# A change to a kernel

A Trainium2 kernel in raw Bass for eight cores. Each change is traced through the code before it is run; then its result is given, and at the end why.

## The inputs

From the reference program:

~~~python
kernel_name = 'mk_adj_preln_d4_adj_r2_6d0a5b'
~~~

The reference program's inputs, by name, type and shape, before any split over the cores:

~~~text
x: float32 [16, 512, 128]
adj: float32 [512, 512]
L0_gnn_W1: float32 [256, 128]
L0_gnn_b1: float32 [256]
L0_gnn_g1: float32 [256]
L0_gnn_be1: float32 [256]
L0_gnn_W2: float32 [128, 256]
L0_gnn_b2: float32 [128]
L0_gnn_g2: float32 [128]
L0_gnn_be2: float32 [128]
L1_gnn_Wg0: float32 [128, 128]
L1_gnn_bg0: float32 [128]
L1_gnn_Wg1: float32 [128, 128]
L1_gnn_bg1: float32 [128]
L1_gnn_Wih: float32 [4, 512, 128]
L1_gnn_Whh: float32 [4, 512, 128]
L1_gnn_bih: float32 [4, 512]
L1_gnn_bhh: float32 [4, 512]
L2_gnn_w1_loop: float32 [128, 128]
L2_gnn_w1_neigh: float32 [128, 128]
L2_gnn_b1: float32 [128]
L2_gnn_w2_loop: float32 [128, 128]
L2_gnn_w2_neigh: float32 [128, 128]
L2_gnn_b2: float32 [128]
L3_gnn_Wc: float32 [128, 128]
L3_gnn_bc: float32 [128]
L3_gnn_g1: float32 [128]
L3_gnn_be1: float32 [128]
L3_gnn_Wq: float32 [128, 128]
L3_gnn_Wk: float32 [128, 128]
L3_gnn_Wv: float32 [128, 128]
L3_gnn_Wo: float32 [128, 128]
L3_gnn_bo: float32 [128]
L3_gnn_g2: float32 [128]
L3_gnn_be2: float32 [128]
L3_gnn_W1: float32 [128, 256]
L3_gnn_b1: float32 [256]
L3_gnn_W2: float32 [256, 128]
L3_gnn_b2: float32 [128]
L3_gnn_g3: float32 [128]
L3_gnn_be3: float32 [128]
~~~

## The kernel

This version passes the check below. Parts that the changes do not touch are left out, as marked.

~~~python
import concourse.bass as bass
from concourse import mybir
from contextlib import ExitStack
P = 128
F32 = mybir.dt.float32
F32R = mybir.dt.float32r
ALU = mybir.AluOpType
ACT = mybir.ActivationFunctionType
X_AXIS = mybir.AxisListType.X
CORES = 8
GRAPHS, NODES, D = 16, 512, 128
OWN = GRAPHS // CORES
NT = NODES // P
HID = 256
# ... lines 15 to 21 stand in the diff
    COLS[_name] = (sum(n for _, n in COLS.values()), _n)
NCOLS = sum(n for _, n in COLS.values())
ROWS = ["L1_bg0", "L1_bg1", "L3_bc", "L3_g1", "L3_be1", "L3_bo", "L3_g2", "L3_be2", "L3_b2", "L3_g3", "L3_be3"]
RANK1 = 3
RANK1_ROWS = ROWS[:3]
BLOCKS = {}
for _name, _n in (("ident", 1), ("L0_W1", 2), ("L0_W2", 2),
# ... lines 29 to 31 left out
    BLOCKS[_name] = (sum(n for _, n in BLOCKS.values()), _n)
NBLOCKS = sum(n for _, n in BLOCKS.values())
EARLY_BLOCKS = 5
PAIRS = GRAPHS // 2
LN_TILES = [2 * NT] * PAIRS + [NT] * (4 * OWN) + [1] * (NT * OWN) + [NT] * OWN
LN_AT = [sum(LN_TILES[:j]) for j in range(len(LN_TILES))]
LN_L1, LN_L2, LN_L3 = PAIRS, PAIRS + OWN, PAIRS + 2 * OWN
LN_X1, LN_X2, LN_OUT = PAIRS + 3 * OWN, PAIRS + 4 * OWN, PAIRS + (4 + NT) * OWN
SECOND = list(range(OWN, GRAPHS)) + list(range(OWN))
S_SLOT, RMAX_SLOT, PA_SLOT = 2, 6, 10
CELLS = [(p, s) for p in range(1, 5) for s in range(p)]
GATES = [(0, 2, 3) if s == 0 else (0, 2, 1, 3) for _, s in CELLS]
LOADS = [(0, (gate,)) for gate in GATES[0]]
for _n in range(1, len(CELLS)):
    LOADS += [(_n, (0, 2)), (_n, (3,) if CELLS[_n][1] == 0 else (1, 3))]
# ... lines 47 to 58 stand in the diff
STACK = len(PRODUCTS) * HD
UNSTACKED = 4
PT_TURNS = 4
KEPT_BY_DVE = [q for q in range(TURNS) if q % 2 == 1]
def build(nc, d, out):
    with ExitStack() as ctx:
        v, a, g, t = nc.vector, nc.scalar, nc.gpsimd, nc.tensor
        def sb(name, shape, dt=F32, where=ctx):
            return where.enter_context(nc.sbuf_tensor(name, shape, dt))
        def sem(name):
            return ctx.enter_context(nc.semaphore(name))
        PS = ctx.enter_context(nc.psum_tensor("PS", [P, 8, NODES], F32))
        def bank(i):
            return PS[:, i, :]
        def bank_tiles(i):
            return PS[:, i, :].rearrange("p (t d) -> p t d", t=NT)
        W = sb("W", [P, NBLOCKS, P])
# ... lines 76 to 78 left out
        ones = sb("ones", [P, P])
        MHALF = sb("MHALF", [P, 2 * NT])
        X = sb("X", [P, OWN, NT, D])
        adjT = sb("adjT", [P, NT, NODES])
# ... lines 83 to 86 left out
        ST = sb("ST", [P, sum(LN_TILES), 6])
        MV = sb("MV", [P, sum(LN_TILES), 2])
        VE = sb("VE", [P, sum(LN_TILES)])
        NMEAN = sb("NMEAN", [P, sum(LN_TILES)])
        RSTD = sb("RSTD", [P, sum(LN_TILES)])
        NBIAS = sb("NBIAS", [P, sum(LN_TILES)])
        bst = sb("bst", [P, 3, GRAPHS, 6])
# ... lines 94 to 97 left out
        tiny = sb("tiny", [P, 64])
        rs_row = sb("rs_row", [RANK1, NODES])
        sign = sb("sign", [RANK1, RANK1])
        bias_rows = sb("bias_rows", [RANK1, len(RANK1_ROWS), D], F32R)
        one_rows = sb("one_rows", [2, P], F32R)
        c11 = sb("c11", [1, 4])
        NS = sb("NS", [P, NT])
# ... lines 105 to 110 stand in the diff
        hn = sb("hn", [P, 2, NT, D])
# ... lines 112 to 120 stand in the diff
            XR = sb("XR", [P, GRAPHS - OWN, NT, D], where=region)
            H1 = sb("H1", [P, 2, GRAPHS, NODES], where=region)
        with ExitStack() as region:
            hr = sb("hr", [P, 2, 2, NODES], where=region)
# ... lines 125 to 133 left out
        with ExitStack() as late:
# ... lines 135 to 141 left out
            GA = sb("GA", [P, OWN, 4, NODES], where=late)
            CC = sb("CC", [P, OWN, NODES], where=late)
            HB = sb("HB", [P, OWN, NODES], where=late)
            IG = sb("IG", [P, OWN, NODES], where=late)
            FC = sb("FC", [P, OWN, NODES], where=late)
            TC = sb("TC", [P, OWN, NODES], where=late)
            XW = sb("XW", [P, OWN, NODES], where=late)
        vT = sb("vT", [P, OWN, NT, D])
        SM = sb("SM", [P, 3, 2, NODES])
        MN = sb("MN", [P, 3, 2])
        SUM = sb("SUM", [P, TILES, HEADS])
        RS = sb("RS", [P, TILES, HEADS])
        PT = sb("PT", [P, PT_TURNS, 2, NODES])
# ... lines 155 to 178 left out
        ident = W[:, 0, :]
# ... lines 180 to 185 left out
        def row(name):
            return ROW[:, ROWS.index(name), :]
        def row4(name):
            return row(name).unsqueeze(1).to_broadcast([P, NT, D])
        def tiles(ap):
# ... lines 191 to 193 left out
        adj_in, adjT_in, w_ident, w_early, w_late, vec_in, row_in = (
            sem(n) for n in ("adj_in", "adjT_in", "w_ident", "w_early", "w_late", "vec_in", "row_in"))
        x_in = [sem(f"x_in{j}") for j in range(PAIRS)]
        const_ok, dve_step = sem("const_ok"), sem("dve_step")
        ln_stats, ln_moments, ln_var, ln_rstd, ln_scale, ln_bias = (sem(f"ln_{n}") for n in ("stats", "moments", "var", "rstd", "scale", "bias"))
        setup_sums, rowsum_ok, rs_ok, deg_ok, dinv_ok, dinvB_ok, mat_hi, mat_lo = (
            sem(n) for n in ("setup_sums", "rowsum_ok", "rs_ok", "deg_ok", "dinv_ok", "dinvB_ok", "mat_hi", "mat_lo"))
# ... lines 201 to 208 stand in the diff
            sem(f"a_{n}") for n in ("norm", "hi", "lo", "agg", "agg_kept", "h", "h_kept", "bn1_stats"))
        bn_var, bn_rstd, bn_affine = (sem(f"bn_{n}") for n in ("var", "rstd", "affine"))
        hr_ok, y_ok, bn2_stats, yaff_ok = (sem(f"b_{n}") for n in ("hr", "y", "bn2_stats", "yaff"))
        adj_lo = sem("adj_lo")
        mask_ok, rank1_ok = sem("mask_ok"), sem("rank1_ok")
        own_norm, own_hi, own_lo, own_agg, own_kept, rows_T, x_ok = (
            sem(f"own_{n}") for n in ("norm", "hi", "lo", "agg", "kept", "rows_T", "x"))
        g_w0, g_h1h, g_h1l, g_agg1, g_kept1, g_w1, hf_ok = (
            sem(f"g_{n}") for n in ("w0", "h1h", "h1l", "agg1", "kept1", "w1", "hf"))
        l_gate, l_act, l_c, l_tc, l_h, l_win = (
            [sem(f"l_{n}{k}") for k in range(OWN)] for n in ("gate", "act", "c", "tc", "h", "win"))
        f_hT, f_hF, f_half, f_c1, f_h1, f_z, f_zh, f_zl, f_c2, f_o = (
            sem(f"f_{n}") for n in ("hT", "hF", "half", "c1", "h1", "z", "zh", "zl", "c2", "o"))
        p_xp, p_xpF, p_wc, p_mul, p_x1, p_t, p_x1F, p_proj, p_hi, p_lo, p_v, p_vc = (
            sem(f"p_{n}") for n in ("xp", "xpF", "wc", "mul", "x1", "t", "x1F", "proj", "hi", "lo", "v", "vc"))
        at_s, at_m, at_e, at_t, at_pd, at_pa, at_pv, at_rb, at_rt, at_rf, at_o, q_wo, q_z, q_aff, q_mul, q_x2 = (
            sem(f"at_{n}") for n in ("s", "m", "e", "t", "pd", "pa", "pv", "rb", "rt", "rf", "o", "wo", "z", "aff", "mul", "x2"))
        q_last = sem("q_last")
        x1b_ok, x2b_ok, xb_ok = sem("x1b_ok"), sem("x2b_ok"), sem("xb_ok")
        m_t, m_xF, m_w1, m_g, m_w2, m_out, stored = (
            sem(f"m_{n}") for n in ("t", "xF", "w1", "g", "w2", "out", "stored"))
# ... lines 230 to 234 left out
        def dve_moments(dve, j, src):
# ... lines 236 to 245 left out
            v.tensor_scalar(NMEAN[:, at], MV[:, at, 0], -1.0, None, ALU.mult).then_inc(ln_var, 1)
# ... lines 247 to 249 left out
        def pool_scales(pool, j):
            pool.wait_ge(ln_rstd, j + 1)
            if j < PAIRS:
                both = ln_of(RSTD, j).rearrange("p (b t) -> p b t", b=2)
                g.tensor_tensor(both, both, dinv.unsqueeze(1).to_broadcast([P, 2, NT]), ALU.mult).then_inc(ln_scale, 1)
                pool.wait_ge(ln_scale, j + 1)
            g.tensor_tensor(ln_of(NBIAS, j), ln_of(NMEAN, j), ln_of(RSTD, j), ALU.mult).then_inc(ln_bias, 1)
# ... lines 257 to 259 left out
        def act_norm_relu(act, j, first, b, dst):
            act.wait_ge(ln_bias, j + 1)
            for i in range(NT):
                last = a.activation(dst[:, i, :], x_rows(b)[:, i, :], ACT.Relu, bias=ln_of(NBIAS, j, first + i), scale=ln_of(RSTD, j, first + i))
                if j >= PAIRS and i % 2 == 1:
                    last.then_inc(own_norm, 1)
            return last
# ... lines 267 to 284 left out
        EIG = (6, 7)
        def eig_src(s):
            return PA if s % 2 == 0 else PB
        def eig_dst(s):
            return PB if s % 2 == 0 else PA
# ... lines 290 to 293 left out
        def act_kept(n):
            return sum(x in BLOCKS_BY_ACT for x in range(n))
        def wait_kept(eng, n):
            if act_kept(n):
                eng.wait_ge(e_act, act_kept(n))
            if n - act_kept(n):
                eng.wait_ge(e_dve, n - act_kept(n))
        def pe_half(pe, n, half):
            s, r = n // NT, n % NT
            if half == 0:
                if n == 0:
                    pe.wait_ge(pa_ok, 1)
                elif r == 0:
                    wait_kept(pe, n)
                elif r >= 2:
                    if n - 2 in BLOCKS_BY_ACT:
                        pe.wait_ge(e_act, act_kept(n - 1))
                    else:
                        pe.wait_ge(e_dve, n - 1 - act_kept(n - 1))
                elif s in NORMED:
                    pe.wait_ge(e_total, NORMED.index(s) + 1)
            for m in (2 * half, 2 * half + 1):
                last = t.matmul(bank(EIG[n % 2]), eig_src(s)[:, m, r * P:(r + 1) * P], eig_src(s)[:, m, :], start=m == 0, stop=m == NT - 1)
            if half == 1:
                last.then_inc(e_done, 1)
# ... lines 319 to 321 left out
        def pe_blocks(pe, blocks):
            for n in range(*blocks):
                pe_block(pe, n)
        def pe_norm(pe, s):
            pe.wait_ge(e_trace, NORMED.index(s) + 1)
            wait_kept(pe, NT * s)
            t.matmul(bank(EIG[1])[:, 0:NT], ones[:], trace_parts, start=True, stop=True).then_inc(e_sum, 1)
        def act_block(act, n):
            s, r = n // NT, n % NT
# ... lines 331 to 337 stand in the diff
                    act_block(act, n)
        def dve_trace(dve, s):
            wait_kept(dve, NT * s)
            for m in range(NT):
                last = v.scalar_tensor_tensor(trace_rows[:, m, :], eig_src(s)[:, m, m * P:(m + 1) * P].bitcast(F32), 1.0, ident,
                                              ALU.mult, ALU.mult, accum_out=trace_parts[:, m:m + 1])
            last.then_inc(e_trace, 1)
        def dve_scale(dve, s):
            i = NORMED.index(s)
            dve.wait_ge(e_sum, i + 1)
            v.reduce_sum(trace, bank(EIG[1])[:, 0:NT], X_AXIS).then_inc(e_total, 1)
            dve.wait_ge(e_total, i + 1)
            v.reciprocal(inv_trace, trace).then_inc(e_scale, 1)
            dve.wait_ge(e_scale, 2 * i + 1)
            v.scalar_tensor_tensor(norm_scale, inv_trace, 512.0, inv_trace, ALU.mult, ALU.mult).then_inc(e_scale, 1)
        def dve_block(dve, n):
            s, r = n // NT, n % NT
# ... lines 355 to 363 stand in the diff
        def dve_blocks(dve, blocks):
            for n in range(*blocks):
                if n not in BLOCKS_BY_ACT:
                    dve_block(dve, n)
        def probs_kept(eng, turns):
            by_dve = sum(q < turns for q in KEPT_BY_DVE)
            if turns:
# ... lines 371 to 380 stand in the diff
                def x_load(j):
                    sp.dma_start(X[:] if j == 0 else XR[:, 2 * j - OWN:2 * j - OWN + 2], d["x"][:, 2 * j:2 * j + 2]).then_inc(x_in[j], 16)
                sp.dma_start(adjT[:], d["adjT"]).then_inc(adjT_in, 16)
# ... lines 384 to 394 left out
                sp.wait_ge(nd_ok, 1)
# ... lines 396 to 409 left out
            def _(act):
                def load_table(func):
                    a.activation(unused[:, tables[0]:tables[0] + 1], ones[:, 0:1], func)
                    tables[0] += 1
                tables = [0]
                def setup():
                    act.wait_ge(adjT_in, 16)
                    for m in range(NT):
                        a.activation(matH[:, m, :], adjT[:, m, :], ACT.Copy).then_inc(mat_hi, 1)
                def normalize(b):
# ... lines 420 to 422 left out
                    act_norm_relu(act, b // 2, NT * (b % 2), b, hn[:, b % 2]).then_inc(norm_ok, 1)
                def row_bounds(m):
                    act.wait_ge(s_ok, m + 1)
                    a.activation(PA[:, m, :], PB[:, m, :].bitcast(F32), ACT.Abs, accum_out=rabs[:, m:m + 1]).then_inc(rabs_ok, 1)
                def scaled(m):
                    act.wait_ge(rshift_ok, 1)
                    a.activation(PA[:, m, :], PB[:, m, :].bitcast(F32), ACT.Copy, scale=rshift).then_inc(pa_scaled, 1)
                def first_pass():
                    for b in range(4):
                        normalize(b)
                        if b == 1:
                            act.wait_ge(setup_sums, 3)
                            a.activation(rs_row[:], PS[0:RANK1, 6, :], ACT.Copy).then_inc(rs_ok, 1)
# ... lines 436 to 447 left out
                def second_pass():
# ... lines 449 to 458 left out
                    for k in range(OWN):
                        a.activation(yaff[:, k, :], bank(4 + k), ACT.Identity, bias=AFF[:, 5:6], scale=AFF[:, 4:5]).then_inc(yaff_ok, 1)
                    act_block(act, E_BN2[0] + 2)
                def layer1():
# ... lines 463 to 465 left out
                    for k in range(OWN):
                        act.wait_ge(own_agg, k + 1)
                        a.activation(aggS[:, k, :], bank(3 * k + 1), ACT.Copy).then_inc(own_kept, 1)
# ... lines 469 to 474 left out
                    for k in range(OWN):
                        act.wait_ge(g_agg1, k + 1)
                        a.activation(aggS[:, k, :], bank(3 * k), ACT.Copy).then_inc(g_kept1, 1)
# ... lines 478 to 480 left out
                def gates(k, n, js):
                    p, s = CELLS[n]
                    width = NODES // p
                    for j in js:
                        gate = GATES[n][j]
                        act.wait_ge(l_gate[k], sum(len(x) for x in GATES[:n]) + j + 1)
                        a.activation(GA[:, k, gate, 0:width], gate_bank(k, n, gate), ACT.Tanh if gate == 2 else ACT.Sigmoid,
# ... lines 488 to 502 left out
                def layer2():
                    for k in range(OWN):
                        act_block(act, E_LN2[0] + 2 * k)
                        act_norm_relu(act, LN_L2 + k, 0, k, hn[:, k])
                    for k in range(OWN):
                        act.wait_ge(f_hT, k + 1)
                        a.activation(hF[:, k, :], bank(3 * k), ACT.Copy).then_inc(f_hF, 1)
                    for k in range(OWN):
                        act.wait_ge(own_agg, OWN + k + 1)
                        a.activation(aggS[:, k, :], bank(3 * k + 1), ACT.Copy).then_inc(own_kept, 1)
                    act_block(act, E_LN2[0] + NT)
# ... lines 514 to 516 left out
                    act_block(act, E_LN2[0] + NT + 2)
                    for k in range(OWN):
                        act.wait_ge(f_z, k + 1)
                        a.activation(flat(zH[:, k]), bank(3 * k), ACT.Copy).then_inc(f_zh, 1)
                    act_block(act, E_LN2[0] + 2 * NT)
                    for k in range(OWN):
                        act.wait_ge(f_c2, k + 1)
# ... lines 524 to 531 stand in the diff
                        a.activation(hF[:, k, :], bank(4 * k), ACT.Copy, scale=two_over[:]).then_inc(p_xpF, 1)
                    x1_kept(0)
                    projections_kept(0)
                    load_table(ACT.Exp)
# ... lines 536 to 539 left out
                def x1_kept(k):
                    act.wait_ge(p_t, k + 1)
                    a.activation(h1F[:, k, :], bank(4 * k + 2), ACT.Copy).then_inc(p_x1F, 1)
                def projections_kept(k):
                    for part in range(2):
                        act.wait_ge(p_proj, 2 * k + part + 1)
                        a.activation(qk[:, k, part, 0, :], bank(4 * k + (3, 0)[part]), ACT.Copy).then_inc(p_hi, 1)
                    act.wait_ge(p_v, k + 1)
                    a.activation(vT[:, k], bank_tiles(4 * k + 1), ACT.Copy).then_inc(p_vc, 1)
                def exps(q):
                    for h in range(2):
                        n = 2 * q + h
                        act.wait_ge(at_m, n + 1)
                        a.activation(SM[:, q % 3, h, :], SM[:, q % 3, h, :], ACT.Exp, bias=MN[:, q % 3, h:h + 1], scale=-1.0,
                                     accum_out=SUM[:, q // 2, n % HEADS:n % HEADS + 1]).then_inc(at_e, 1)
                def sums_kept(tile):
# ... lines 556 to 558 left out
                    a.activation(RF[:, tile % 2, :], bank(6 + tile % 2)[:, P:2 * P], ACT.Copy).then_inc(at_rf, 1)
                def attention():
                    for q in range(TURNS):
# ... lines 562 to 565 left out
                        for h in range(1 if q in KEPT_BY_DVE else 2):
                            act.wait_ge(at_t, 2 * q + h + 1)
                            a.activation(PT[:, q % PT_TURNS, h, :], bank(4 + h), ACT.Copy).then_inc(at_pa, 1)
                        if q + 2 < TURNS:
                            exps(q + 2)
                def feedforward():
                    for k in range(OWN):
                        act.wait_ge(m_t, k + 1)
                        a.activation(hF[:, k, :], bank(ff_bank(k, 0)), ACT.Copy).then_inc(m_xF, 1)
# ... lines 575 to 589 left out
            def _(pool):
                def low_part(b):
# ... lines 592 to 595 left out
                    g.tensor_tensor(hnL[:, b % 2], hn[:, b % 2], hnH[:, b % 2].bitcast(F32), ALU.subtract).then_inc(lo_ok, 1)
                def x2_shifted(i):
# ... lines 598 to 601 left out
                    g.tensor_tensor(x2b[:, i // NT, i % NT, :], x1[:, i // NT, i % NT, :], row("L3_b2"), ALU.add).then_inc(x2b_ok, 1)
                g.memset(ones[:], 1.0).then_inc(const_ok, 1)
                g.memset(MHALF[:], -0.5).then_inc(const_ok, 1)
                pool.wait_ge(const_ok, 2)
                for m in range(2, NT):
                    pool.wait_ge(mat_hi, m + 1)
                    g.tensor_tensor(matL[:, m, :], adjT[:, m, :], matH[:, m, :].bitcast(F32), ALU.subtract).then_inc(mat_lo_pool, 1)
                pool_power(pool, 0)
                pool.wait_ge(deg_ok, 1)
                g.tensor_tensor(dinv, deg, MHALF[:, 0:NT], ALU.pow).then_inc(dinv_ok, 1)
# ... lines 612 to 618 left out
                for b in range(GRAPHS):
# ... lines 620 to 624 left out
                    if 0 <= m < NT:
                        pool.wait_ge(adj_in, 16)
                        g.tensor_tensor(PB[:, m, :], adjN[:, m, :], adjT[:, m, :], ALU.add).then_inc(s_ok, 1)
# ... lines 628 to 647 left out
                for i in range(TILES - 1):
# ... lines 649 to 651 left out
                    g.tensor_scalar(Z1[:, k, j, :], Z[:, k, j, :], ln_of(RSTD, LN_X2 + i), ln_of(NBIAS, LN_X2 + i), ALU.mult, ALU.add).then_inc(q_aff, 1)
                    pool.wait_ge(q_aff, i + 1)
                    g.tensor_tensor(Z1[:, k, j, :], Z1[:, k, j, :], row("L3_g2"), ALU.mult).then_inc(q_mul, 1)
                    pool.wait_ge(q_mul, i + 1)
                    g.tensor_tensor(x1[:, k, j, :], Z1[:, k, j, :], row("L3_be2"), ALU.add).then_inc(q_x2, 1)
# ... lines 657 to 664 left out
            def _(dve):
                count = [0]
                def step(ins):
                    count[0] += 1
                    ins.then_inc(dve_step, 1)
                    dve.wait_ge(dve_step, count[0])
# ... lines 671 to 681 left out
                def high_part(b):
# ... lines 683 to 685 left out
                    v.tensor_copy(hnH[:, b % 2], hn[:, b % 2]).then_inc(hi_ok, 1)
                def setup():
# ... lines 688 to 701 left out
                    v.tensor_tensor(deg, deg, bank(6)[:, 0:NT], ALU.add).then_inc(deg_ok, 1)
                    v.tensor_copy(rowsum, bank(6)[:, 0:NT]).then_inc(rowsum_ok, 1)
# ... lines 704 to 718 left out
                def aggregated(b):
# ... lines 720 to 722 left out
                    v.tensor_tensor(aggS[:, b % 2, :], bank(b % 2), dinvB[:], ALU.mult).then_inc(agg_kept, 1)
                def eig_start(b):
                    if b == RMAX_SLOT:
                        dve.wait_ge(rabs_ok, NT)
                        v.reduce_max(rmax, rabs, X_AXIS).then_inc(rmax_ok, 1)
                    if b == RMAX_SLOT + 2:
                        dve.wait_ge(rmaxT_ok, 1)
                        v.reduce_max(c11[:, 0:1], PS[0:1, 6, 0:P], X_AXIS).then_inc(c11_ok, 1)
                    if b == RMAX_SLOT + 4:
                        dve.wait_ge(shift_ps, 1)
                        step(v.tensor_scalar(shift, bank(6)[:, P:P + 1], 1e-30, None, ALU.max))
                        v.reciprocal(rshift, shift).then_inc(rshift_ok, 1)
# ... lines 735 to 740 left out
                def first_pass():
# ... lines 742 to 756 left out
                    dve.wait_ge(bn1_stats, GRAPHS)
                    bn_moments((0, 1))
                    dve.wait_ge(bn_rstd, 1)
                    step(v.tensor_tensor(AFF[:, 0:2], bve[:, 0:2], cols("L0_g1"), ALU.mult))
                    step(v.tensor_tensor(AFF[:, 2:4], bmv[:, 0:2, 0], AFF[:, 0:2], ALU.mult))
                    v.tensor_tensor(AFF[:, 2:4], cols("L0_be1"), AFF[:, 2:4], ALU.subtract).then_inc(bn_affine, 1)
                    dve_blocks(dve, E_BN1)
                def mask(part):
                    if part == 0:
                        step(v.tensor_scalar(NB[:], adjN[:], 0.0, None, ALU.is_gt))
                    if part == 1:
                        step(v.reduce_max(any_, NB[:], X_AXIS))
                    if part == 2:
                        step(v.tensor_scalar(NB[:], NB[:], 1.0, 1e9, ALU.subtract, ALU.mult))
                    if part == 3:
                        for m in range(NT):
                            v.tensor_scalar(NB[:, m, :], NB[:, m, :], any_[:, m:m + 1], None, ALU.mult)
                        v.tensor_scalar(NS[:], any_, -SCALE, None, ALU.mult).then_inc(mask_ok, 1)
                def rank1_factors(part):
                    if part == 0:
                        dve.wait_ge(rs_ok, 1)
                        v.tensor_scalar(sign[:], ident[0:RANK1, 0:RANK1], -2.0, 1.0, ALU.mult, ALU.add)
                        v.tensor_copy(one_rows[:], ones[0:2, :])
                        v.tensor_copy(bias_high[:], ROW[0:RANK1, 0:len(RANK1_ROWS), :])
                        step(v.tensor_copy(rs_high[:], rs_row[:]))
                    if part == 1:
                        v.tensor_scalar(bias_signed[:], bias_high[:].bitcast(F32), sign[:, 1:2], None, ALU.mult)
                        step(v.tensor_scalar(rs_signed[:], rs_high[:].bitcast(F32), sign[:, 2:3], None, ALU.mult))
                    if part == 2:
                        v.scalar_tensor_tensor(flat(bias_rows[:]), flat(ROW[0:RANK1, 0:len(RANK1_ROWS), :]), ident[0:RANK1, 1:2], flat(bias_signed[:]),
                                               ALU.mult, ALU.add)
                        v.scalar_tensor_tensor(sum_rows[:], rs_row[:], ident[0:RANK1, 2:3], rs_signed[:], ALU.mult, ALU.add).then_inc(rank1_ok, 1)
                def second_pass():
                    dve.wait_ge(agg_ok, GRAPHS)
# ... lines 791 to 808 stand in the diff
                    step(v.tensor_tensor(bmean[:, 2:3], col("L0_b2"), bmean[:, 2:3], ALU.subtract))
                    dve.wait_ge(bn_rstd, 2)
                    step(v.tensor_tensor(AFF[:, 4:5], bve[:, 2:3], col("L0_g2"), ALU.mult))
                    step(v.tensor_tensor(AFF[:, 5:6], bmean[:, 2:3], AFF[:, 4:5], ALU.mult))
                    v.tensor_tensor(AFF[:, 5:6], AFF[:, 5:6], col("L0_be2"), ALU.add).then_inc(bn_affine, 1)
                    dve_block(dve, E_BN2[0] + 1)
                    dve_block(dve, E_BN2[0] + 3)
# ... lines 816 to 819 left out
                    dve_block(dve, E_LN1[0] + 1)
# ... lines 821 to 823 left out
                def rows_split(layer, k):
                    for half in range(2):
                        rows = slice(2 * half, 2 * half + 2)
                        dve.wait_ge(own_norm, 2 * (OWN * layer + k) + half + 1)
                        v.tensor_copy(hnH[:, k, rows], hn[:, k, rows]).then_inc(own_hi, 1)
                        dve.wait_ge(own_hi, 2 * (OWN * layer + k) + half + 1)
                        v.tensor_tensor(hnL[:, k, rows], hn[:, k, rows], hnH[:, k, rows].bitcast(F32), ALU.subtract).then_inc(own_lo, 1)
                def layer1():
                    rows_split(0, 0)
                    dve_block(dve, E_LN1[0] + 3)
                    rows_split(0, 1)
                    for k in range(OWN):
# ... lines 836 to 843 stand in the diff
                    gate, cc = GA[:, k, :, 0:width], CC[:, k, 0:width]
                    done = sum(len(x) for x in GATES[:n])
                    dve.wait_ge(l_act[k], done + 2)
                    if s == 0:
                        v.tensor_tensor(cc, gate[:, 0], gate[:, 2], ALU.mult).then_inc(l_c[k], 1)
                    else:
                        v.tensor_tensor(IG[:, k, 0:width], gate[:, 0], gate[:, 2], ALU.mult)
                        dve.wait_ge(l_act[k], done + 3)
                        step(v.tensor_tensor(FC[:, k, 0:width], gate[:, 1], cc, ALU.mult))
                        v.tensor_tensor(cc, IG[:, k, 0:width], FC[:, k, 0:width], ALU.add).then_inc(l_c[k], 1)
                def hidden(k, n):
# ... lines 855 to 857 left out
                    dve.wait_ge(l_act[k], sum(len(x) for x in GATES[:n + 1]))
                    dst = window(LG[:, k, :], p, s) if s == p - 1 else HB[:, k, 0:width]
                    v.tensor_tensor(dst, GA[:, k, 3, 0:width], TC[:, k, 0:width], ALU.mult).then_inc(l_h[k], 1)
                def lstm_blocks(slot):
                    for i in range(*halves_before(slot)):
                        if i % 2 == 1:
                            dve_blocks(dve, (E_LSTM[0] + i // 2, E_LSTM[0] + i // 2 + 1))
                def lstm():
                    for n in range(len(CELLS)):
                        if n:
                            hidden(1, n - 1)
                        lstm_blocks(2 * n)
                        cell_state(0, n)
# ... lines 871 to 889 stand in the diff
                    rows_split(1, 1)
                    for k in range(OWN):
                        v.scalar_tensor_tensor(X[:, k], hn[:, k], 0.5, X[:, k], ALU.mult, ALU.add).then_inc(f_half, 1)
                    dve_block(dve, E_LN2[0] + NT + 1)
                    for k in range(OWN):
# ... lines 895 to 900 stand in the diff
                        dve.wait_ge(f_half, k + 1)
# ... lines 902 to 917 stand in the diff
                    v.tensor_scalar(two_over[:], two_over[:], 2.0, None, ALU.mult).then_inc(two_ok, 1)
                def head_moments(k):
                    dve.wait_ge(p_wc, k + 1)
                    dve_moments(dve, LN_X1 + k, lambda i: bank_tiles(4 * k + 1)[:, i, :])
                def head_gain(k):
                    dve.wait_ge(ln_moments, LN_X1 + k + 1)
                    for i in range(NT):
                        last = v.scalar_tensor_tensor(x1[:, k, i, :], bank_tiles(4 * k + 1)[:, i, :], MV[:, LN_AT[LN_X1 + k] + i, 0:1],
                                                      row("L3_g1"), ALU.subtract, ALU.mult)
                    last.then_inc(p_mul, 1)
                def head_rows(k):
                    dve.wait_ge(p_mul, k + 1)
                    dve.wait_ge(ln_rstd, LN_X1 + k + 1)
                    for i in range(NT):
                        last = v.scalar_tensor_tensor(x1[:, k, i, :], x1[:, k, i, :], ln_of(RSTD, LN_X1 + k, i), row("L3_be1"), ALU.mult, ALU.add)
                    step(last)
                    v.scalar_tensor_tensor(x1[:, k], x1[:, k], 0.0, hn[:, k], ALU.max, ALU.add).then_inc(p_x1, 1)
# ... lines 935 to 950 left out
                def mask_scores(q):
# ... lines 952 to 954 left out
                    for h in range(2):
                        dve.wait_ge(at_s, 2 * q + h + 1)
                        v.tensor_tensor_reduce(out=SM[:, q % 3, h, :], in0=bank(2 * (q % 2) + h), in1=NB[:, j, :], scale=NS[:, j:j + 1],
                                               scalar=3e38, op0=ALU.add, op1=ALU.min, accum_out=MN[:, q % 3, h:h + 1]).then_inc(at_m, 1)
                def sums(tile):
# ... lines 960 to 963 left out
                    v.tensor_copy(RB[:, tile % 2], RS[:, tile, :].unsqueeze(2).to_broadcast([P, HEADS, HD])).then_inc(at_rb, 1)
                def output(tile):
# ... lines 966 to 968 left out
                    v.tensor_tensor(oT[:, tile % 2, :], bank(6 + tile % 2)[:, 0:P], RF[:, tile % 2, :], ALU.mult).then_inc(at_o, 1)
# ... lines 970 to 976 left out
                def attention():
# ... lines 978 to 999 left out
                    v.scalar_tensor_tensor(x1[:, OWN - 1, NT - 1, :], tile, ln_of(RSTD, LN_X2 + TILES - 1), row("L3_be2"),
                                           ALU.mult, ALU.add).then_inc(q_last, 1)
# ... lines 1002 to 1028 left out
            def _(pe):
                def setup():
# ... lines 1031 to 1038 left out
                    for m in range(NT):
                        last = t.matmul(bank(7)[:, m * P:(m + 1) * P], dinv[:, m:m + 1].to_broadcast([P, P]), ident, start=True, stop=True)
                    last.then_inc(setup_sums, 1)
                    pe.wait_ge(rowsum_ok, 1)
                    for m in range(NT):
                        last = t.matmul(PS[0:RANK1, 6, m * P:(m + 1) * P], rowsum[:, m:m + 1].to_broadcast([P, RANK1]), ident, start=True, stop=True)
# ... lines 1045 to 1050 left out
                def eig_start(b):
                    if b == RMAX_SLOT + 1:
                        pe.wait_ge(rs_ok, 1)
                        pe.wait_ge(rmax_ok, 1)
                        t.transpose(PS[0:1, 6, 0:P], rmax, ident).then_inc(rmaxT_ok, 1)
                    if b == RMAX_SLOT + 3:
                        pe.wait_ge(c11_ok, 1)
                        t.matmul(bank(6)[:, P:P + 1], ones[0:1, :], c11[:, 0:1], start=True, stop=True).then_inc(shift_ps, 1)
                def first_pass():
# ... lines 1060 to 1063 left out
                    for b in range(GRAPHS):
# ... lines 1065 to 1070 left out
                        if b + 2 < GRAPHS:
                            aggregate(b + 2)
                        eig_start(b)
                def second_pass():
# ... lines 1075 to 1082 stand in the diff
                        to = bank(i % 4 if i < GRAPHS - OWN else 4 + i - (GRAPHS - OWN))
# ... lines 1084 to 1092 stand in the diff
                        transposes(bank_tiles(3 * k), [yaff[:, k, i * P:(i + 1) * P] for i in range(NT)]).then_inc(rows_T, 1)
                def layer1():
                    pe.wait_ge(adj_lo, 1)
                    pe.wait_ge(w_late, 16)
                    pe.wait_ge(yaff_ok, OWN)
                    pe_blocks(pe, (E_LN1[0], E_LN1[0] + NT))
                    for k in range(OWN):
                        over_nodes_split(bank(3 * k + 1), hnH[:, k], hnL[:, k], pe=pe, parts=2 * k).then_inc(own_agg, 1)
                    pe_block(pe, E_LN1[0] + NT)
                    pe.wait_ge(rank1_ok, 1)
                    for k in range(OWN):
# ... lines 1104 to 1107 left out
                        pe_block(pe, E_LN1[0] + NT + 1 + k)
                    for k in range(OWN):
                        pe.wait_ge(g_h1l, k + 1)
                        over_nodes_split(bank(3 * k), tiles(h1H[:, k, :]), tiles(h1L[:, k, :])).then_inc(g_agg1, 1)
                        if k == 0:
                            pe_block(pe, E_LN1[0] + NT + 3)
                    for k in range(OWN):
# ... lines 1115 to 1121 stand in the diff
                        pe.wait_ge(hf_ok, k + 1)
                        src = HF[:, k, :]
                    else:
                        pe.wait_ge(l_h[k], last_of(p - 1) + 1)
# ... lines 1126 to 1147 left out
                def lstm_halves(slot):
                    for i in range(*halves_before(slot + 1)):
                        pe_half(pe, E_LSTM[0] + i // 2, i % 2)
                def lstm():
# ... lines 1152 to 1165 left out
                                    x_part(k, n + 1, lambda: lstm_halves(2 * n + k))
                                else:
                                    lstm_halves(2 * n + k)
                    for k in range(OWN):
# ... lines 1170 to 1176 stand in the diff
                    for k in range(OWN):
                        pe.wait_ge(own_norm, 2 * (OWN + k + 1))
                        transposes(bank_tiles(3 * k), [hn[:, k, i, :] for i in range(NT)]).then_inc(f_hT, 1)
                        over_nodes_split(bank(3 * k + 1), hnH[:, k], hnL[:, k], pe=pe, parts=2 * (OWN + k)).then_inc(own_agg, 1)
                    n = E_LN2[0] + NT
# ... lines 1182 to 1188 left out
                    for k in range(OWN):
                        pe.wait_ge(f_h1, k + 1)
                        to_node_major(bank_tiles(3 * k), h1F[:, k, :], w("L2_w2_neigh")).then_inc(f_z, 1)
                        if k == 0:
# ... lines 1193 to 1198 stand in the diff
                        over_nodes_split(bank(3 * k + 1), zH[:, k], zL[:, k], start=False).then_inc(f_c2, 1)
                        pe_block(pe, n + 6 + k)
                    for k in range(OWN):
                        pe.wait_ge(f_o, k + 1)
# ... lines 1203 to 1213 stand in the diff
                            last = t.matmul(bank(4 * k)[:, m * P:(m + 1) * P], hn[:, k, m, :], lamI[:], start=False, stop=m == NT - 1)
                        last.then_inc(p_xp, 1)
                    for k in range(OWN):
                        t.matmul(bank_tiles(4 * k + 1), one_rows[:], bias_of("L3_bc", 2).unsqueeze(1).to_broadcast([2, NT, D]), start=True, stop=False)
# ... lines 1218 to 1237 left out
                def keep_warm(ps, products):
                    for _ in range(products):
                        t.matmul(ps[:, 0:P], ones[:], ident, start=True, stop=True)
# ... lines 1241 to 1274 left out
                def sums_T(tile):
                    pe.wait_ge(at_rb, tile + 1)
                    t.transpose(bank(6 + tile % 2)[:, P:2 * P], RB[:, tile % 2].rearrange("p h e -> p (h e)"), ident).then_inc(at_rt, 1)
# ... lines 1278 to 1345 left out
        elif name in ("L1_Wih", "L1_Whh"):
# ... lines 1347 to 1377 left out
~~~

## The check

Each version is built for the chip and then run in the instruction-level simulator with its race detector on. The run must end, and the outputs must be finite and agree with the reference within bounds. A version can fail by a data race, a semaphore race, a deadlock, NaN or inf, wrong values, a read of memory that it has not written, or a refusal by the build. The simulator fills memory that was never written with NaN and refuses most reads of bytes that still belong to an earlier tile. The race detector takes semaphore waits and drains, with what follows from them, as order. Queue order serves between TensorE's matmuls and transposes, except in the row-tile case below; on another engine it does not order a compute instruction's write after an earlier compute instruction's read, whatever the distance. It also counts as data races, when nothing orders them, two engines on one PSUM bank and 32-partition quadrant, reads included; two matmuls from different row tiles of one tiling mode into one bank and quadrant; and two Pool instructions in which different Q7 cores both read or both write the same 16 partitions, the cores being counted from each operand's start partition. A wait on an engine's compute instruction covers its earlier compute instructions. Most reads of SBUF or PSUM bytes last written under another tensor's name are refused, padding included.

## Change 1, to the kernel above

~~~diff
--- before.py
+++ after.py
@@ -15,7 +15,7 @@
 HEADS, HD = 4, 32
 EPS = 1e-5
 SCALE = 1.0 / (HD ** 0.5)
-SQUARINGS = 12
+SQUARINGS = 11
 COLS = {}
 for _name, _n in (("L0_b1", 2), ("L0_g1", 2), ("L0_be1", 2), ("L0_b2", 1), ("L0_g2", 1), ("L0_be2", 1),
                   ("L2_b1", 1), ("L2_b2", 1), ("L3_b1", 2), ("L1_bih", 16), ("L1_bhh", 16), ("adj_diag", NT)):
@@ -47,12 +47,11 @@
 GATES_UP_TO = [sum(len(gates) for _, gates in LOADS[:i + 1]) for i in range(len(LOADS))]
 RING = 3
 PACKED = (3, 4)
-E_BN1, E_PASS, E_BN2, E_LN1, E_LSTM, E_LN2, E_LN3 = (0, 4), (4, 12), (12, 16), (16, 24), (24, 36), (36, 48), (48, 52)
-PASS_SLOT = 5
-NORMED = (3, 6, 9)
+E_BN1, E_BN2, E_LN1, E_LSTM, E_LN2, E_LN3 = (0, 4), (4, 8), (8, 16), (16, 28), (28, 40), (40, 44)
+NORMED = (4, 7, 9)
 LSTM_HALVES = [2, 2, 2, 0, 2, 2, 2, 1, 1, 2, 0, 2, 2, 0, 1, 1, 2, 0, 0, 0]
 assert sum(LSTM_HALVES) == 2 * (E_LSTM[1] - E_LSTM[0])
-BLOCKS_BY_ACT = [n for n in range(NT * SQUARINGS) if (n % 2 == 0 and not E_PASS[0] <= n < E_PASS[1] and not E_LSTM[0] <= n < E_LSTM[1])]
+BLOCKS_BY_ACT = [n for n in range(NT * SQUARINGS) if n >= E_LN3[0] or n % 2 == 0 and not E_LSTM[0] <= n < E_LSTM[1]]
 TILES = OWN * NT
 TURNS = 2 * TILES
 PRODUCTS = ((1, 0), (0, 1), (0, 0))
@@ -105,6 +104,7 @@
         unused = sb("unused", [P, 4])
         two_over = sb("two_over", [P, 1])
         lamI = sb("lamI", [P, P])
+        start_vec = sb("start_vec", [P, NT], F32R)
         Dg = sb("Dg", [P, NT, P])
         trace_rows = Dg
         dinvB = sb("dinvB", [P, NODES])
@@ -112,9 +112,10 @@
         hnH = sb("hnH", [P, 2, NT, D], F32R)
         hnL = sb("hnL", [P, 2, NT, D], F32R)
         aggS = sb("aggS", [P, 2, NODES])
-        rowsum, colsum, deg, dinv, rabs, any_, num_parts, den_parts, trace_parts = (tiny[:, NT * i:NT * i + NT] for i in range(9))
+        rowsum, colsum, deg, dinv, rabs, any_, applied, eig_vec, trace_parts = (tiny[:, NT * i:NT * i + NT] for i in range(9))
         rmax, shift, rshift, trace, inv_trace, norm_scale, lam = (tiny[:, 9 * NT + i:9 * NT + i + 1] for i in range(7))
-        num_den = tiny[:, 9 * NT + 8:9 * NT + 10]
+        den, num = (tiny[:, 9 * NT + 7 + i:9 * NT + 8 + i] for i in range(2))
+        row_sums = tiny[:, 9 * NT + 9:9 * NT + 9 + NT]
         NB = adjN
         stacks = (powers, mats)
         with ExitStack() as region:
@@ -201,8 +202,8 @@
         mat_lo_dve, mat_lo_pool, dg_ok, s_ok = sem("mat_lo_dve"), sem("mat_lo_pool"), sem("dg_ok"), sem("s_ok")
         rabs_ok, rmax_ok, rmaxT_ok, c11_ok, shift_ps, rshift_ok, pa_scaled, pa_ok = (
             sem(n) for n in ("rabs_ok", "rmax_ok", "rmaxT_ok", "c11_ok", "shift_ps", "rshift_ok", "pa_scaled", "pa_ok"))
-        e_done, e_act, e_dve, e_trace, e_sum, e_total, e_scale = (
-            sem(f"eig_{n}") for n in ("done", "act", "dve", "trace", "sum", "total", "scale"))
+        e_done, e_act, e_dve, e_trace, e_sum, e_total, e_scale, e_start, e_vec, e_den = (
+            sem(f"eig_{n}") for n in ("done", "act", "dve", "trace", "sum", "total", "scale", "start", "vec", "den"))
         stacked = [[sem(f"stacked{k}_{pair}") for pair in range(HEADS // 2)] for k in range(OWN)]
         nd_ok, nd_ps, two_ok, lamI_ok = (sem(n) for n in ("nd_ok", "nd_ps", "two_ok", "lamI_ok"))
         norm_ok, hi_ok, lo_ok, agg_ok, agg_kept, h_ok, h_kept, bn1_stats = (
@@ -331,7 +332,10 @@
             if s in NORMED:
                 act.wait_ge(e_scale, 2 * NORMED.index(s) + 2)
             act.wait_ge(e_done, n + 1)
-            a.activation(eig_dst(s)[:, r, :], bank(EIG[n % 2]), ACT.Copy, scale=norm_scale if s in NORMED else 1.0).then_inc(e_act, 1)
+            if s == SQUARINGS - 1:
+                a.activation(eig_dst(s)[:, r, :], bank(EIG[n % 2]), ACT.Copy, accum_out=row_sums[:, r:r + 1]).then_inc(e_act, 1)
+            else:
+                a.activation(eig_dst(s)[:, r, :], bank(EIG[n % 2]), ACT.Copy, scale=norm_scale if s in NORMED else 1.0).then_inc(e_act, 1)
         def act_blocks(act, blocks):
             for n in range(*blocks):
                 if n in BLOCKS_BY_ACT:
@@ -355,9 +359,7 @@
             if s in NORMED:
                 dve.wait_ge(e_scale, 2 * NORMED.index(s) + 2)
             dve.wait_ge(e_done, n + 1)
-            if s == SQUARINGS:
-                quotient(r)
-            elif s in NORMED:
+            if s in NORMED:
                 v.tensor_scalar(eig_dst(s)[:, r, :], bank(EIG[n % 2]), norm_scale, None, ALU.mult).then_inc(e_dve, 1)
             else:
                 v.tensor_copy(eig_dst(s)[:, r, :], bank(EIG[n % 2])).then_inc(e_dve, 1)
@@ -371,10 +373,6 @@
                 eng.wait_ge(at_pa, 2 * turns - by_dve)
             if by_dve:
                 eng.wait_ge(at_pd, by_dve)
-        def quotient(r):
-            v.scalar_tensor_tensor(GA[:, 0, r, :], bank(EIG[r % 2]), 1.0, adjT[:, r, :], ALU.mult, ALU.mult, accum_out=num_parts[:, r:r + 1])
-            v.scalar_tensor_tensor(GA[:, 1, r, 0:P], bank(EIG[r % 2])[:, r * P:(r + 1) * P], 1.0, ident, ALU.mult, ALU.mult,
-                                   accum_out=den_parts[:, r:r + 1]).then_inc(e_dve, 1)
         with nc.Block() as block:
             @block.sync
             def _(sp):
@@ -524,8 +522,11 @@
                         a.activation(oF[:, k, :], bank(3 * k + 1), ACT.Relu, bias=col("L2_b2")).then_inc(f_o, 1)
                     act_block(act, E_LN2[0] + 2 * NT + 2)
                 def heads():
-                    for k in range(OWN):
-                        act_norm_relu(act, LN_L3 + k, 0, k, hn[:, k])
+                    act_blocks(act, E_LN3)
+                    act_norm_relu(act, LN_L3, 0, 0, hn[:, 0])
+                    act.wait_ge(e_vec, 1)
+                    a.activation(GA[:, 1, 1, :], bank(EIG[1]), ACT.Square, accum_out=den).then_inc(e_den, 1)
+                    act_norm_relu(act, LN_L3 + 1, 0, 1, hn[:, 1])
                     for k in range(OWN):
                         act.wait_ge(two_ok, 1)
                         act.wait_ge(p_xp, k + 1)
@@ -791,18 +792,11 @@
                     diagonal(lambda m: adjT[:, m, m * P:(m + 1) * P], adj_lo)
                     v.tensor_tensor(GB[:], cols("L1_bih"), cols("L1_bhh"), ALU.add)
                     for i in range(GRAPHS):
-                        if i == GRAPHS - 1:
-                            dve_scale(dve, NORMED[0])
                         dve.wait_ge(y_ok, i + 1)
                         v.bn_stats(bst[:, 2, i, :], bank(i % 4 if i < GRAPHS - OWN else 4 + i - (GRAPHS - OWN))).then_inc(bn2_stats, 1)
                         if i % 2 == 1:
                             mask(i // 2)
                             rank1_factors(i // 2 - 4)
-                        n = E_PASS[0] + i - PASS_SLOT
-                        if E_PASS[0] <= n < E_PASS[1]:
-                            dve_block(dve, n)
-                        if n == E_PASS[1]:
-                            dve_trace(dve, NORMED[0])
                     dve.wait_ge(bn2_stats, GRAPHS)
                     bn_moments((2,))
                     step(v.tensor_tensor(bmean[:, 2:3], bmv[:, 2:3, 0], col("L0_b2"), ALU.add))
@@ -836,8 +830,8 @@
                         dve.wait_ge(g_h1h, k + 1)
                         v.scalar_tensor_tensor(h1L[:, k, :], bank(3 * k + 2), 0.0, h1H[:, k, :].bitcast(F32), ALU.max, ALU.subtract).then_inc(g_h1l, 1)
                         dve_block(dve, E_LN1[0] + NT + 2 * k + 1)
-                    dve_trace(dve, NORMED[1])
-                    dve_scale(dve, NORMED[1])
+                    dve_trace(dve, NORMED[0])
+                    dve_scale(dve, NORMED[0])
                 def cell_state(k, n):
                     p, s = CELLS[n]
                     width = NODES // p
@@ -871,19 +865,25 @@
                         hidden(0, n)
                         lstm_blocks(2 * n + 1)
                         cell_state(1, n)
-                    dve_trace(dve, NORMED[2])
+                    dve_trace(dve, NORMED[1])
                     hidden(1, len(CELLS) - 1)
                     for k in range(OWN):
                         dve.wait_ge(rows_T, OWN + k + 1)
                         v.tensor_tensor(X[:, k], X[:, k], bank_tiles(RING * k), ALU.add).then_inc(x_ok, 1)
                         own_moments(LN_L2, k)
                         if k == 0:
-                            dve_scale(dve, NORMED[2])
+                            dve_scale(dve, NORMED[1])
                     dve_block(dve, E_LN2[0] + 1)
-                def quotient_sums():
-                    wait_kept(dve, E_LN3[1])
-                    v.reduce_sum(num_den[:, 0:1], num_parts, X_AXIS)
-                    v.reduce_sum(num_den[:, 1:2], den_parts, X_AXIS).then_inc(nd_ok, 1)
+                def vector_applied(tiles):
+                    if tiles[0] == 0:
+                        dve.wait_ge(e_vec, 1)
+                    for m in tiles:
+                        v.scalar_tensor_tensor(GA[:, 0, m, :], bank(EIG[1]), 1.0, adjT[:, m, :], ALU.mult, ALU.mult, accum_out=applied[:, m:m + 1])
+                        last = v.scalar_tensor_tensor(GA[:, 1, m, 0:P], bank(EIG[1])[:, m * P:(m + 1) * P], 1.0, ident, ALU.mult, ALU.mult,
+                                                      accum_out=eig_vec[:, m:m + 1])
+                    if tiles[-1] == NT - 1:
+                        step(last)
+                        v.scalar_tensor_tensor(GA[:, 1, 0, 0:NT], applied, 1.0, eig_vec, ALU.mult, ALU.mult, accum_out=num).then_inc(nd_ok, 1)
                 def layer2():
                     rows_split(1, 0)
                     dve_block(dve, E_LN2[0] + 3)
@@ -895,6 +895,9 @@
                         dve.wait_ge(f_zh, k + 1)
                         v.tensor_tensor(flat(zL[:, k]), bank(3 * k), flat(zH[:, k].bitcast(F32)), ALU.subtract).then_inc(f_zl, 1)
                         dve_block(dve, E_LN2[0] + NT + 3 + 2 * k)
+                        if k == 0:
+                            dve_trace(dve, NORMED[2])
+                            dve_scale(dve, NORMED[2])
                     dve_block(dve, E_LN2[0] + 2 * NT + 3)
                     for k in range(OWN):
                         dve.wait_ge(rows_T, 2 * OWN + k + 1)
@@ -902,16 +905,18 @@
                         v.scalar_tensor_tensor(X[:, k], bank_tiles(3 * k + 2), 0.5, X[:, k], ALU.mult, ALU.add).then_inc(x_ok, 1)
                         if k == 0:
                             own_moments(LN_L3, 0)
-                            dve_blocks(dve, (E_LN3[0], E_LN3[0] + 2))
                 def laplacian():
                     own_moments(LN_L3, 1)
+                    dve.wait_ge(e_act, act_kept(E_LN3[1]))
+                    v.tensor_copy(start_vec[:], row_sums).then_inc(e_start, 1)
                     rows_split(2, 0)
-                    dve_blocks(dve, (E_LN3[0] + 2, E_LN3[1]))
-                    quotient_sums()
+                    vector_applied((0, 1))
                     rows_split(2, 1)
+                    vector_applied((2, 3))
                     dve.wait_ge(nd_ps, 1)
-                    step(v.reciprocal(lam, bank(7)[:, 1:2]))
-                    step(v.tensor_tensor(lam, lam, bank(7)[:, 0:1], ALU.mult))
+                    dve.wait_ge(e_den, 1)
+                    step(v.reciprocal(lam, den))
+                    step(v.tensor_tensor(lam, lam, bank(EIG[0])[:, 0:1], ALU.mult))
                     step(v.tensor_scalar(lam, lam, 1e-8, None, ALU.add))
                     v.tensor_scalar(lamI[:], ident, lam, -0.5, ALU.mult, ALU.mult).then_inc(lamI_ok, 1)
                     step(v.reciprocal(two_over[:], lam))
@@ -1075,8 +1080,6 @@
                     pe.wait_ge(h_kept, GRAPHS)
                     pe_blocks(pe, E_BN1)
                     for i in range(GRAPHS):
-                        if i == GRAPHS - 1:
-                            pe_norm(pe, NORMED[0])
                         pe.wait_ge(hr_ok, i + 1)
                         if 4 <= i < GRAPHS - OWN:
                             pe.wait_ge(bn2_stats, i - 3)
@@ -1084,9 +1087,6 @@
                         for h in range(2):
                             last = t.matmul(to, w("L0_W2", h), hr[:, i % 2, h, :], start=h == 0, stop=h == 1)
                         last.then_inc(y_ok, 1)
-                        n = E_PASS[0] + i - PASS_SLOT
-                        if E_PASS[0] <= n < E_PASS[1]:
-                            pe_blocks(pe, (n, n + 1))
                     pe_blocks(pe, E_BN2)
                     for k in range(OWN):
                         pe.wait_ge(yaff_ok, k + 1)
@@ -1115,7 +1115,7 @@
                         t.matmul(bank(3 * k + 1), bias_of("L1_bg1"), sum_rows[:], start=True, stop=False)
                         pe.wait_ge(g_kept1, k + 1)
                         t.matmul(bank(3 * k + 1), w("L1_Wg1"), aggS[:, k, :], start=False, stop=True).then_inc(g_w1, 1)
-                    pe_norm(pe, NORMED[1])
+                    pe_norm(pe, NORMED[0])
                 def x_part(k, n, between=None):
                     p, s = CELLS[n]
                     if p == 1:
@@ -1170,7 +1170,7 @@
                         pe.wait_ge(l_h[k], len(CELLS))
                         transposes(bank_tiles(RING * k), [LG[:, k, i * P:(i + 1) * P] for i in range(NT)]).then_inc(rows_T, 1)
                         if k == 0:
-                            pe_norm(pe, NORMED[2])
+                            pe_norm(pe, NORMED[1])
                 def layer2():
                     pe_blocks(pe, (E_LN2[0], E_LN2[0] + NT))
                     pe.wait_ge(x_ok, 2 * OWN)
@@ -1193,6 +1193,8 @@
                             pe_block(pe, n + 3)
                     for k in range(OWN):
                         t.matmul(bank(3 * k + 1), w("L2_w2_loop"), h1F[:, k, :], start=True, stop=False)
+                        if k == 0:
+                            pe_norm(pe, NORMED[2])
                         pe_block(pe, n + 4 + k)
                     for k in range(OWN):
                         pe.wait_ge(f_zl, k + 1)
@@ -1203,11 +1205,14 @@
                         transposes(bank_tiles(3 * k + 2), [oF[:, k, i * P:(i + 1) * P] for i in range(NT)]).then_inc(rows_T, 1)
                     pe_blocks(pe, E_LN3)
                 def heads():
+                    pe.wait_ge(e_start, 1)
+                    for m in range(NT):
+                        last = t.matmul(bank(EIG[1]), start_vec[:, m:m + 1].to_broadcast([P, P]), eig_src(SQUARINGS)[:, m, :], start=m == 0, stop=m == NT - 1)
+                    last.then_inc(e_vec, 1)
                     for k in range(OWN):
                         over_nodes_split(bank(4 * k), hnH[:, k], hnL[:, k], stop=False, pe=pe, parts=2 * (2 * OWN + k))
-                        if k == 0:
-                            pe.wait_ge(nd_ok, 1)
-                            t.matmul(bank(7)[:, 0:2], ones[:], num_den, start=True, stop=True).then_inc(nd_ps, 1)
+                    pe.wait_ge(nd_ok, 1)
+                    t.matmul(bank(EIG[0])[:, 0:1], ones[:], num, start=True, stop=True).then_inc(nd_ps, 1)
                     pe.wait_ge(lamI_ok, 1)
                     for k in range(OWN):
                         for m in range(NT):
~~~

### Trace

1. Hunks in order.
 - `SQUARINGS` 12 to 11.
 - `E_*` ranges renumbered without `E_PASS`. `NORMED` is (4, 7, 9). `BLOCKS_BY_ACT` takes all n >= 40.
 - New `start_vec` [P, 4] F32R.
 - `tiny` views: `applied`, `eig_vec`, `den`, `num`, `row_sums`.
 - Semaphores `e_start`, `e_vec`, `e_den`.
 - `act_block`: `accum_out` in the last squaring.
 - `dve_block`: quotient branch gone, as is `quotient`.
 - ACT `heads`: the last four blocks, then a Square of bank 7 into `GA[:, 1, 1, :]` and `den`.
 - DVE `second_pass`: pass blocks, trace and scale removed.
 - DVE layer1, lstm and layer2: NORMED indices moved, with a new trace and scale in layer2.
 - `vector_applied` replaces `quotient_sums`, reading bank 7 and writing `GA[:, 0, m]` and `GA[:, 1, m, 0:P]`.
 - `laplacian` uses `start_vec`, `den` and bank 6.
 - PE: norms moved; `heads` gains the vector matmul into bank 7 and the sum into bank 6.

2. Counts. Do the new ranges tile the squarings? 0-4, 4-8, 8-16, 16-28, 28-40 and 40-44 give 44 = 4*11 blocks. `LSTM_HALVES` sums to 24 = 2*(28-16), so the assert holds. The last squaring s = 10 has `eig_dst(10)` = PB, and `eig_src(11)` = PB, so the vector matmul takes the finished matrix.

3. `tiny` columns. The nine groups end at 36 and seven scalars fill 36..42. `den` is 43, `num` 44 and `row_sums` 45..48. The tile has 64 columns and these do not overlap. `row_sums[:, r]` is written by ACT for r = 0..3 before DVE's `dve.wait_ge(e_act, act_kept(E_LN3[1]))`, so the copy into `start_vec` reads written bytes.

4. Normalisations. For s = 4, DVE traces and scales at the end of layer1, after blocks 8..15, and PE runs `pe_norm(pe, NORMED[0])` there. Block 17 (r = 1) waits `e_total` 1, and DVE block 16 waits `e_scale` 2; both are supplied. For s = 7, the trace follows the LSTM blocks, and block 29 waits `e_total` 2.

5. Can the new s = 9 norm deadlock? DVE keeps block 35 inside its k = 0 turn, then traces after `wait_kept(36)`. ACT keeps 28, 30, 32 and 34; DVE keeps 29, 31, 33 and 35. PE issued block 35 at `pe_block(pe, n + 3)` with n = 32, ahead of `pe_norm`, which waits `e_trace` 3. DVE then waits `e_sum` 3, which that norm gives without needing anything from DVE's k = 1 turn. Block 36 goes to bank 6, and block 37 waits `e_total` 3 before overwriting bank 7. ACT's block 36 waits `e_scale` 6, given by DVE. PE's wait on `f_zl` 1 was met before DVE's trace. `norm_scale` is rewritten only after all earlier blocks are kept, through `wait_kept` in `dve_trace`. No cycle is visible; the lines producing `f_h1` are left out.

6. The last squaring. PE blocks 40..43 wait by `r == 0` on `wait_kept(40)`, and blocks 42 and 43 wait on ACT having kept 40 and 41. ACT runs `act_blocks(act, E_LN3)` first in `heads`, and the writes into PB follow `e_done` >= 41, after PE's reads of PB in squaring 9. The kept blocks release DVE's `e_start`. PE then waits `e_start` 1 before writing bank 7, by which time ACT has read block 43 out of it.

 Operands: `start_vec` is F32R, written by a Vector copy, and is broadcast along the free dimension as the stationary operand. Each Vector instruction of `vector_applied` has only one PSUM input; the second is `adjT` or `ident`. The final product reads SBUF only.

7. Bank 7 after the vector matmul. PE does `last.then_inc(e_vec, 1)`. Two engines take it.
 ACT: `act_norm_relu(act, LN_L3, 0, 0, hn[:, 0])`, then `act.wait_ge(e_vec, 1)`, then `a.activation(GA[:, 1, 1, :], bank(EIG[1]), ACT.Square, accum_out=den).then_inc(e_den, 1)`.
 DVE: `rows_split(2, 0)`, then `vector_applied((0, 1))`, whose only wait is `dve.wait_ge(e_vec, 1)`, and which reads `bank(EIG[1])` twice for each of m = 0 and m = 1.
 Does anything order the Square against these reads? `rows_split(2, 0)` waits `own_norm` 2*(2*2+0)+0+1 = 9 and then 10. These increments come from the i = 1 and i = 3 activations of the k = 0 norm, which ACT issues before the Square. They therefore say nothing about the Square's completion. DVE's `dve.wait_ge(e_den, 1)` stands only after `vector_applied((2, 3))` and `nd_ps`. In the other direction, ACT's Square waits for nothing that DVE increments after its bank 7 reads.
 So ACT and DVE read bank 7 on all 128 partitions with no order between them. The Trainium skill's PSUM page counts a ScalarE read against a VectorE read of one bank and quadrant as a collision, with wrong data as a result.

8. The scratch outputs are a second question: do they share bytes? ACT writes `GA[:, 1, 1, :]`, 512 columns. DVE at m = 1 writes `GA[:, 1, m, 0:P]`, which is `GA[:, 1, 1, 0:128]`. These overlap in SBUF, and the same missing wait leaves them unordered: a write against a write.

9. Second half. `rows_split(2, 1)` waits `own_norm` 11, raised by the k = 1 norm that ACT runs after the Square. A wait on an engine's compute instruction covers its earlier compute instructions, so `vector_applied((2, 3))` is ordered behind the Square. Only the (0, 1) part is exposed.

10. Tail. `step(last)` precedes the product that forms `num`, so `applied` and `eig_vec` are complete. Its `nd_ok` releases PE's sum into bank 6, long free after ACT kept block 42. `nd_ps` and `e_den` precede the reads of bank 6 and `den`. The Sync DMAs behind `nd_ok` come after the Square too, through step 9. The chain from `e_start` through `e_vec`, `own_norm`, `nd_ok`, `nd_ps` and `lamI_ok` has no cycle.

11. Ranking. The unordered ACT and DVE reads of bank 7 are fixed by the printed waits and do not depend on values; the overlapping scratch write in `GA` is a second race from the same place. No earlier build refusal or hang was found, so the forecast is a report of a data race, with the PSUM bank conflict in `heads` against `vector_applied((0, 1))` as the likely first report.

Verdict before the run: it fails with a data race (chance of passing: 4 in 100).

### Result

The version failed with a data race.

~~~text
PsumBankConflict: PSUM bank conflict (core 0): DVE READ(PS) and the earlier Activation READ(PS) both use PSUM bank 7, partitions 0-31, and nothing orders them: the earlier instruction is Activation instruction #293 and engine DVE is only synchronized with Activation instructions through #292.
Prior Instruction I-625 : ACT Activation wait:S[eig_vec]>=1 out=[dt.float32@GA_set+2560:[[4096, 128], [1, 512]], dt.float32@tiny_set+43:[[64, 128], [1, 1]]] in=[dt.float32@PS_set+3584:[[4096, 128], [1, 512]], 0, 1, 0] func=ActivationFunctionType.Square  update:S[eig_den]++1
Current Instruction I-1929 : DVE TensorScalarPtr wait:S[eig_vec]>=1 out=[dt.float32@GA_set:[[4096, 128], [1, 512]], dt.float32@tiny_set+24:[[64, 128], [1, 1]]] in=[dt.float32@PS_set+3584:[[4096, 128], [1, 512]], 1, dt.float32@adjT_set:[[2048, 128], [1, 512]]] op0=AluOpType.mult reverse0=False op1=AluOpType.mult reverse1=False apply_transpose=False is_tensor_scalar_addr=False is_scalar_tensor_tensor=True is_tensor_tensor_scan=False negate_second_output=False 
~~~

## Trying a fix

Step 7 found this: Activation #293, the Square updating `eig_den`, and DVE's `vector_applied((0, 1))` both read bank 7 after only `eig_vec`. DVE must wait for `e_den` before its first read; that also orders the `GA[:, 1, 1, 0:P]` overlap of step 8.

~~~diff
--- before.py
+++ after.py
@@ -878,4 +878,5 @@
                     if tiles[0] == 0:
                         dve.wait_ge(e_vec, 1)
+                        dve.wait_ge(e_den, 1)
                     for m in tiles:
                         v.scalar_tensor_tensor(GA[:, 0, m, :], bank(EIG[1]), 1.0, adjT[:, m, :], ALU.mult, ALU.mult, accum_out=applied[:, m:m + 1])
~~~

The Square raises `e_den` on completion, so every DVE read of bank 7 and every scratch write into `GA` now follows it. The Square waits only for `e_vec` and the k = 0 norm, whose halves `rows_split(2, 0)` already awaited, so no cycle arises. The remaining risk is a second fault hidden behind the first, in the left-out users of `GA`, or in the numerical bounds of the new quotient. Chance of passing: 87 in 100.

The patched version passed the check.

The pass confirms that the added wait removes the conflict and closes no cycle; the patched version was not run on a chip. It cures the fault and gives up only the overlap of the Square with DVE's m = 0 and m = 1 products. Ordering the Square after those products would also do. The forecast's "every DVE read of bank 7" is too wide: `dve_block` reads that bank earlier, for odd n.

## Why change 1 failed

The deciding rule, stated by the check and by the Trainium skill's PSUM page, is that two engines may not use one bank and quadrant unordered, reads included. Before the change DVE alone read the quotient's products out of banks 6 and 7, in `quotient`, so they had no second reader to be ordered against. A chip would be harmed if the reads overlap in time: the PSUM page measured wrong data and status 1004 for colliding ScalarE and VectorE reads.

The trace in hindsight. The forecast was right, by the reported cause, and step 7 decided it. Step 8's overlapping write was a second real fault from the same missing wait; no message reports it, and the added wait orders it too. Step 9 holds: only the (0, 1) half was exposed. The pass bears out, for the simulator, steps 5 and 10 on deadlock and step 6 on the last squaring, the `start_vec` operand and the one PSUM input of each product in `vector_applied`, since the patched version keeps all of these. Step 5 rested partly on left-out lines for `f_h1`, and step 10's remark on the Sync DMAs rested on left-out lines too.

To carry over. When a change has two engines consume one PSUM bank after the same producer semaphore, check that a wait or a chain of waits orders the two consumers wherever they use the same quadrant, even if both only read. Without such an order their scratch outputs must not overlap either.
